# A change to a kernel

A Trainium2 kernel in raw Bass. Each change is traced through the code before it is run; then its result is given, and at the end why.

## The inputs

From the reference program:

~~~python
kernel_name = 'mk_cond_resid_d4_seqx_r4_582bd2'
~~~

The reference program's inputs, by name, type and shape:

~~~text
x: float32 [16, 256, 256]
condB_tauraws: float32 [16]
cond_256: float32 [16, 64]
condB_bn2: float32 [16]
cond_1024: float32 [16, 256]
itok_B_0_2: int32 [16]
fside_Bx8_0: float32 [16, 8]
condB_sharedgateprob: float32 [16]
itok_B_0_7: int32 [16]
L0_cond_tau_ctx: float32 []
L0_cond_Wg: float32 [256, 512]
L0_cond_bg: float32 [256]
L0_cond_Wn1: float32 [64, 256]
L0_cond_bn1: float32 [64]
L0_cond_Wsoma: float32 [256, 256]
L0_cond_bsoma: float32 [256]
L0_cond_Wtemp: float32 [256, 256]
L0_cond_btemp: float32 [256]
L0_cond_Wout: float32 [256, 256]
L0_cond_gamma: float32 [256]
L0_cond_beta: float32 [256]
L1_cond_W1: float32 [256, 64]
L1_cond_b1: float32 [64]
L1_cond_v: float32 [64]
L2_cond_Wg: float32 [8, 256, 1024]
L2_cond_Wu: float32 [8, 256, 1024]
L2_cond_Wd: float32 [8, 1024, 256]
L2_cond_Sg: float32 [256, 1024]
L2_cond_Su: float32 [256, 1024]
L2_cond_Sd: float32 [1024, 256]
L3_cond_W1: float32 [256, 1024]
L3_cond_b1: float32 [1024]
L3_cond_W2: float32 [1024, 192]
L3_cond_b2: float32 [192]
L3_cond_We: float32 [8, 1024, 64]
L3_cond_be: float32 [8, 64]
~~~

## The kernel

This version passes the check below. Parts that the changes do not touch are left out, as marked.

~~~python
from contextlib import ExitStack
import concourse.bass as bass
from concourse import mybir
P = 128
B, S, D = 16, 256, 256
T = B * S
DH = D // P
BB = 2
BT = BB * S
NBLK = T // BT
ND = 16
NE, F = 8, 1024
FC = F // P
PART, NSH = 64, 192
A = 64
HEAD = NE + 1
JOIN = [0, 9, 16, 20, 26, 30, 36, 40]
LAST = [j + NE for j in JOIN]
def members(k):
    return [b for b in range(NBLK) if JOIN[b] <= k <= LAST[b]]
HEAD_RUN = [k + 1 for k in LAST]
HEAD_RUN[-2] = HEAD_RUN[-1]
RUNS = []
# ... lines 24 to 27 left out
WSLOTS = 9
WROW = DH * P * 2 + D
NRAW = 3
LAG = 12.0
HROW = DH * P + NSH
FIRST_CUT = 23
BEHIND = 20
PIECES = 47
PRE = 7
NPRE = BB * PRE
PARTS = [(u, k) for u in range(NPRE) for k in range(4)]
EARLY = {29: 0, 32: 1, 37: 2, 43: 3}
DEPTH = 3
NACC = 4
NEG = -1e30
STEPS, CHUNKS = [], []
# ... lines 44 to 47 left out
UPS, CLOSES = [], []
# ... lines 49 to 51 left out
FIRST_USE = {n: min(i for i, st in enumerate(STEPS) if st[3] == n) for n in range(len(CHUNKS))}
LAST_USE = {n: max(i for i, st in enumerate(STEPS) if st[3] == n) for n in range(len(CHUNKS))}
FINAL_EXPERT = [max(i for i, st in enumerate(STEPS) if st[1] == b and st[0] != HEAD) for b in range(NBLK)]
FINAL_HEAD = [max(i for i, st in enumerate(STEPS) if st[1] == b) for b in range(NBLK)]
FIRST_PAIR = [min(i for i, st in enumerate(STEPS) if st[1] == b) for b in range(NBLK)]
def cut_after(n):
    return LAST_USE[n - WSLOTS] if n >= WSLOTS else None
def side_cost(b, j):
    if 7 <= j < 7 + ND:
        return 2.1
    if b == 0 and j in (1, 26, 30, 32, 45):
        return 0.0
    return {0: 1.3, 5: 1.0, 34: 1.7, 36: 1.4, 42: 1.5, 24: 0.0, 25: 0.0, 29: 0.0, 37: 0.0, 43: 0.0}.get(j, 0.7)
def step_budget(i):
    return 2.4 if FIRST_USE[STEPS[i][3]] == i else 3.4
ON_PE = {2, 3, 4, 5, 27, 31, 33, 38, 39, 41, 44, 46} | set(range(7, 7 + ND))
def order():
# ... lines 69 to 79 left out
        for _ in range((1 if j < 12 and s == 0 else 2) if 7 <= j < 7 + ND else 0):
# ... lines 81 to 103 left out
    res = {0: BB}
# ... lines 105 to 109 left out
    def piece():
        b, s, j = rest[made[0]]
        made[0] += 1
        out.append(("side", b, s, j))
        if j == PIECES - 1:
            res[b] = res.get(b, 0) + 1
        return side_cost(b, j)
    def back():
        i = queue.pop(0)
        out.append(("back", i))
        backs.add(i)
# ... lines 121 to 136 left out
    def pace(i):
        need = {b: sum(side_cost(x, j) for x, _, j in rest[made[0]:ready[b] + 1]) for b in range(NBLK)}
        given, most = 0.0, 0.0
        for k in range(i, len(STEPS)):
            if FIRST_PAIR[STEPS[k][1]] == k:
                most = max(most, need[STEPS[k][1]] / max(1.0, given - 18.0))
            given += step_budget(k)
        return min(1.1, most)
# ... lines 145 to 190 left out
                    credit -= piece()
                for n in range(begun, cut):
                    out.append(("cut_lo", n))
    out.append(("late", queue[-1]))
    while queue:
        back()
    return out
SIDE_PE = (["h1", "soma", "mod", "gate"] + [f"mix{d}" for d in range(ND)]
           + ["tgate", "proj", "var", "attn", "score", "xT", "probT", "pooled"])
SIDE_ACT = (["x_hi", "ctx_hi", "h1", "soma", "mod", "gate", "alpha",
             "t_hi", "tgate", "p_hi", "sq", "q_hi", "cen", "std", "attn", "exp", "xT", "probT"])
SIDE_DVE = (["ctx", "x_lo", "ctx_lo", "mod", "mod_hi", "modpair", "gated"]
            + [f"{what}{d}" for d in range(ND) for what in ("mul", "scan")]
            + ["t_lo", "prod", "p_lo", "q_lo", "rstd", "norm", "affine", "x1", "score",
               "max", "top", "xT_lo", "den", "rden", "prob", "probT_lo", "res"])
SIDE_POOL = [f"add{d}" for d in range(1, ND)]
SPLITS = {"x_hi", "ctx_hi", "t_hi", "p_hi", "q_hi", "x_lo", "ctx_lo", "t_lo", "p_lo", "q_lo", "xT_lo", "probT_lo"}
def stages_in(stages, s, b):
    if 1 <= b <= PRE and stages is not SIDE_DVE:
        return [x for x in stages if x not in ("h1", "soma", "mod")]
    if b:
        return stages
    plain = [x for x in stages if x not in SPLITS and not (s and x == "alpha")]
    if s == 0 and "soma" in plain:
        plain.remove("soma")
        plain.insert(plain.index("mix1" if "mix1" in plain else "alpha") + 1, "soma")
    return plain
def at(stages, s, b, name):
    return sum(len(stages_in(stages, s, x)) for x in range(b)) + stages_in(stages, s, b).index(name) + 1
SETUP_DVE = ["memsets", "mean", "alpha1", "alpha", "blmax", "bltop", "small", "row_sum", "blsum", "blend", "bias",
             "lo0", "lo4", "lo8"]
SETUP_POOL = ["row_mean", "centred", "typ", "t0", "t1", "t2", "cnt0", "cnt1", "sg", "ex", "row", "rows",
              "onehot"]
SETUP_ACT = ["tau", "blexp0", "blexp1", "hi0", "hi4", "hi8"]
def residual_stack_kernel(nc, xT, chunks, head_chunks, sidew, vec128, w64, penalties, ident, we_rows,
# ... lines 226 to 228 left out
    ALU, ACT = mybir.AluOpType, mybir.ActivationFunctionType
    AX = mybir.AxisListType.X
    ctx = ExitStack()
    with ctx:
        def sb(name, shape, dt=fp32):
            return ctx.enter_context(nc.sbuf_tensor(name, shape, dt))
        def sem(name):
            return ctx.enter_context(nc.semaphore(name))
        spots = []
        def cut_slot(name, i):
            spots.append(-(-nc.sbuf_base // 32) * 32)
            return sb(f"{name}{i}", [P, WROW], f32r)
# ... lines 241 to 248 left out
        def hidden(name, i):
            hid_spots.append(-(-nc.sbuf_base // 32) * 32)
            return sb(f"{name}{i}", [P, BT], f32r)
# ... lines 252 to 255 left out
        ema = [sb(f"ema{s}", [P, DH, S]) for s in range(BB)]
        gated = [sb(f"gated{s}", [P, DH, S]) for s in range(BB)]
        temporal = [sb(f"temporal{s}", [P, DH, S]) for s in range(BB)]
        trace = [[sb(f"trace{s}_{i}", [P, DH, S]) for i in range(3)] for s in range(BB)]
        soma = [sb(f"soma{s}", [P, DH, S]) for s in range(BB)]
        small = [sb(f"small{s}", [P, S]) for s in range(BB)]
        mod_pair = [sb(f"mod_pair{s}", [P, S], f32r) for s in range(BB)]
        stat = [sb(f"stat{s}", [P, S]) for s in range(BB)]
        one_hi = [sb(f"one_hi{s}", [P, DH, S], f32r) for s in range(BB)]
        one_lo = [sb(f"one_lo{s}", [P, DH, S], f32r) for s in range(BB)]
        two_hi = [sb(f"two_hi{s}", [P, DH, S], f32r) for s in range(BB)]
        two_lo = [sb(f"two_lo{s}", [P, DH, S], f32r) for s in range(BB)]
        free = spots[len(EARLY):WSLOTS] + spots[WSLOTS + len(EARLY):]
        pre_x = [nc.alloc_sbuf_tensor_at(f"pre_x{i}", [P, DH, S], fp32, offset=at_) for i, at_ in enumerate(free)]
        pre_soma = [nc.alloc_sbuf_tensor_at(f"pre_soma{i}", [P, DH * S], fp32, offset=at_)
# ... lines 271 to 273 left out
        soma_rows = nc.dram_tensor("soma_rows", (NPRE, P, DH * S), fp32, kind="Internal").ap()
        mod_rows = nc.dram_tensor("mod_rows", (NPRE, ND, S), fp32, kind="Internal").ap()
        top = [sb(f"top{s}", [P, 2]) for s in range(BB)]
        den = [sb(f"den{s}", [P, 2]) for s in range(BB)]
        NSPLIT = 10 * D + 2 * A
# ... lines 279 to 281 left out
        parts = acc[3][:, 1, S:S + 6 * B].rearrange("p (n b j) -> p n b j", n=3, b=B)
        def weight(at_, halves, width):
            plain = acc[at_ // (4 * D)][:].rearrange("p h t -> p (h t)")[:, at_ % (4 * D):at_ % (4 * D) + halves * width]
            return [t.rearrange("p (k e) -> p k e", k=halves) for t in (
                side_hi[:, at_:at_ + halves * width], side_lo[:, at_:at_ + halves * width], plain)]
# ... lines 287 to 308 left out
        alpha = sb("alpha", [P, ND + 1])
# ... lines 310 to 323 left out
        bank = [ctx.enter_context(nc.psum_tensor(f"bank{i}", [P, 512], fp32)) for i in range(6)]
        ps_gate, ps_up, ps_side = bank[0:2], bank[2:4], bank[4:6]
        ps_both = [p[:].rearrange("p (h t) -> p h t", h=2) for p in ps_side]
        lead_gate, lead_alpha, lead_mix = ps_up[1][:].rearrange("p (h t) -> p h t", h=2), ps_up[0], ps_gate
        ps_out = ctx.enter_context(nc.psum_tensor("ps_out", [P, DH, BT], fp32))
# ... lines 329 to 331 left out
        s_x = [[sem(f"x_in{s}_{i}") for i in range(2)] for s in range(BB)]
        s_we = [sem(f"we_in{i}") for i in range(2 * BB)]
        s_pen = [sem(f"penalty_in{s}") for s in range(BB)]
        s_prex = [sem(f"pre_x_in{i}") for i in range(len(pre_x))]
        s_store = [sem(f"pre_out{i}") for i in range(3)]
        s_back = [sem(f"pre_back{s}") for s in range(BB)]
        s_y = [sem(f"y_out{i}") for i in range(NACC)]
        su_dve, su_act, su_pe, su_pool = (sem(f"setup_{n}") for n in ("dve", "act", "pe", "pool"))
        l_pe, l_act, l_dve, l_pool = ([sem(f"lane{s}_{n}") for s in range(BB)] for n in ("pe", "act", "dve", "pool"))
        pre_pe, pre_act = sem("pre_pe"), sem("pre_act")
        s_wlo, s_whi, s_rhi, s_rlo = sem("w_lo"), sem("w_hi"), sem("res_hi"), sem("res_lo")
        s_gate, s_up, s_act, s_hid = sem("gate"), sem("up"), sem("activated"), sem("hidden")
        s_hhi, s_hlo, s_down, s_acc = sem("hidden_hi"), sem("hidden_lo"), sem("down"), sem("acc")
        s_half, s_acc0 = sem("down_half"), sem("acc_half")
        ORDER = order()
        SPLIT_AT = {}
# ... lines 348 to 350 left out
        HEAD_CUT = {}
# ... lines 352 to 354 left out
        def f(t):
            return t.bitcast(fp32)
        def su(stages, name):
            return stages.index(name) + 1
        def pe_at(s, b, name):
            return at(SIDE_PE, s, b, name)
        def act_at(s, b, name):
            return at(SIDE_ACT, s, b, name)
        def dve_at(s, b, name):
            return at(SIDE_DVE, s, b, name)
        def pool_at(s, b, name):
            return at(SIDE_POOL, s, b, name)
        def x_at(b):
            return 16 * (b // 2 + 1)
# ... lines 369 to 372 left out
        def _(sp):
            def load_x(b, s):
                q = b * BB + s
                sp.dma_start(x_in[s][b % 2][:], x_blk[:, :, q * S:(q + 1) * S]).then_inc(s_x[s][b % 2], 16)
            def fetch(n):
                if n >= len(CHUNKS):
                    return
                e, b, c = CHUNKS[n]
                if n >= NRAW:
                    sp.wait_ge(s_wlo, n - NRAW + 1)
                raw = w_raw[n % NRAW]
                if e == HEAD:
                    sp.dma_start(raw[:, 0:HROW], head_chunks[c]).then_inc(s_raw[n % NRAW], 16)
                else:
                    sp.dma_start(raw[:], chunks[e, c]).then_inc(s_raw[n % NRAW], 16)
            def load_pre(u):
                q = BB + u
                sp.dma_start(pre_x[u % len(pre_x)][:], x_blk[:, :, q * S:(q + 1) * S]).then_inc(s_prex[u % len(pre_x)], 16)
            def pre(u, k):
                if k == 2:
                    sp.wait_ge(pre_act, 3 * u + 2)
                    sp.dma_start(soma_rows[u], pre_soma[u % 3][:]).then_inc(s_store[u % 3], 16)
                elif k == 3:
                    sp.wait_ge(pre_act, 3 * u + 3)
                    sp.dma_start(mod_rows[u], pre_mod[u % 3][0:ND, :]).then_inc(s_store[u % 3], 16)
                    if u + len(pre_x) < NPRE:
                        load_pre(u + len(pre_x))
            def pre_back(b, s):
                u = (b - 1) * BB + s
                sp.wait_ge(l_dve[s], dve_at(s, b, "ctx"))
                sp.wait_ge(s_store[u % 3], 32 * (u // 3 + 1))
                sp.dma_start(soma[s][:].rearrange("p h t -> p (h t)"), soma_rows[u]).then_inc(s_back[s], 16)
                sp.dma_start(stat[s][0:ND, :], mod_rows[u]).then_inc(s_back[s], 16)
            load_x(0, 0)
            for i in (2, 0):
                sp.dma_start(stage[i], sidew[:, 4 * D * i:min(4 * D * (i + 1), NSPLIT)]).then_inc(s_sidew[i], 16)
            load_x(0, 1)
            sp.dma_start(stage[1], sidew[:, 4 * D:8 * D]).then_inc(s_sidew[1], 16)
            sp.dma_start(typ_i[:], types.partition_broadcast(P)).then_inc(s_route, 16)
            sp.dma_start(ge[:], gates.partition_broadcast(P)).then_inc(s_route, 16)
            sp.dma_start(sg[:, 0, :], shared_gate.partition_broadcast(P)).then_inc(s_route, 16)
            sp.dma_start(ex_i[:], experts.partition_broadcast(P)).then_inc(s_route, 16)
            sp.dma_start(be_sb, be_pad[:]).then_inc(s_late, 16)
            sp.dma_start(wa1_t[:].rearrange("p k a -> p (k a)"), sidew[:, NSPLIT:NSPLIT + 2 * P]).then_inc(s_late, 16)
            sp.dma_start(idn[:], ident[:]).then_inc(s_late, 16)
            for u in range(min(NPRE, len(pre_x))):
                load_pre(u)
# ... lines 420 to 446 left out
        def _(pe):
            mm = nc.tensor.matmul
            def plain_sum(out, pairs):
                for i, (w, x) in enumerate(pairs):
                    last = mm(out, w, x, start=i == 0, stop=i == len(pairs) - 1)
                return last
            def exact_sum(out, quads, start=True, stop=True, lone=True):
                for i, (wh, wl, xh, xl) in enumerate(quads):
                    end = stop and i == len(quads) - 1
                    mm(out, wh, xl, start=start and i == 0, stop=False, skip_group_check=not lone)
                    mm(out, wl, xh, start=False, stop=False, skip_group_check=not lone)
                    last = mm(out, wh, xh, start=False, stop=end, skip_group_check=not lone)
                return last
            def project(both, w, b, xs, halves=range(DH)):
                for h in halves:
                    c = slice(h * P, (h + 1) * P)
                    if b == 0:
                        last = plain_sum(both[:, h, :], [(w[2][:, k, c], x[0]) for k, x in enumerate(xs)])
                    else:
                        last = exact_sum(both[:, h, :], [(w[0][:, k, c], w[1][:, k, c], *x) for k, x in enumerate(xs)])
                return last
            def side(b, s, j):
# ... lines 469 to 492 left out
                elif j == 4:
                    if lead:
                        pe.wait_ge(s_sidew[0], 16)
                        pe.wait_ge(l_dve[s], dve_at(s, b, "ctx"))
                        project(lead_gate, wg, b, one + two, [0])
                    if b == 0:
                        pe.wait_ge(s_vec, 32)
                    pe.wait_ge(l_act[s], act_at(s, b, "h1" if lead else "soma"))
                    mm(ps[:, 0:S], wn2, sm[:], start=True, stop=True).then_inc(l_pe[s], 1)
                elif j == 5:
                    if b == 0:
                        pe.wait_ge(s_sidew[0], 16)
                        pe.wait_ge(l_dve[s], dve_at(s, b, "ctx"))
                    else:
                        pe.wait_ge(l_dve[s], dve_at(s, b, "ctx_lo"))
                    if lead:
                        last = project(lead_gate, wg, b, one + two, [1])
                    else:
                        if not ahead:
                            pe.wait_ge(l_act[s], act_at(s, b, "mod"))
                        last = project(both, wg, b, one + two)
                    last.then_inc(l_pe[s], 1)
                elif 7 <= j < 7 + ND:
                    d = j - 7
                    if d == 0:
                        if not lead:
                            pe.wait_ge(l_act[s], act_at(s, b, "alpha" if b else "gate"))
                        pe.wait_ge(l_dve[s], dve_at(s, b, "modpair"))
                        if b == 0:
                            pe.wait_ge(su_dve, su(SETUP_DVE, "small"))
                    elif not lead:
                        pe.wait_ge(l_dve[s], dve_at(s, b, f"scan{d - 1}" if b else f"mul{d - 1}"))
                    elif d > 1:
                        pe.wait_ge(l_dve[s], dve_at(s, b, f"mul{d - 2}"))
                    mm((lead_mix[d % 2] if lead else ps)[:, 0:S], sel[:, d:d + 1].broadcast_to([P, P]), mod_pair[s][:],
                       start=True, stop=True).then_inc(l_pe[s], 1)
                elif j == 27:
                    pe.wait_ge(l_dve[s], dve_at(s, b, f"scan{ND - 1}" if b == 0 else "t_lo"))
                    if b == 0:
                        pe.wait_ge(l_pool[s], pool_at(s, b, f"add{ND - 1}"))
                        pe.wait_ge(l_act[s], act_at(s, b, "soma"))
                    project(both, wtemp, b, tk).then_inc(l_pe[s], 1)
                elif j == 31:
                    pe.wait_ge(l_dve[s], dve_at(s, b, "prod" if b == 0 else "p_lo"))
                    pe.wait_ge(l_act[s], act_at(s, b, "tgate"))
                    if b == 0:
                        pe.wait_ge(su_pool, su(SETUP_POOL, "centred"))
                    project(both, wout, b, pk).then_inc(l_pe[s], 1)
                elif j == 33:
                    if b == 0:
                        pe.wait_ge(l_act[s], act_at(s, b, "sq" if lead else "cen"))
                        last = plain_sum((lead_mix[0] if lead else ps)[:, 0:S],
                                         [(f(mean_w[:]), gated[s][:, h, :]) for h in range(DH)])
# ... lines 546 to 606 left out
            def front(i):
                e, b, c, n = STEPS[i]
                k, slot = n % WSLOTS, b % 2
                if i == 0:
                    pe.wait_ge(pre_act, 3 * NPRE)
                if i == FIRST_USE[n]:
                    pe.wait_ge(s_wlo, n + 1)
                if c == 0:
                    pe.wait_ge(s_rlo, SPLIT_AT[b, "head" if e == HEAD else "experts"])
                if i > 1:
                    if STEPS[i - 2][0] == HEAD:
                        pe.wait_ge(s_act, i - 1)
                    else:
                        pe.wait_ge(s_hid, UPS[i - 2])
                def quads(at_):
                    cols = [slice(at_ + h * P, at_ + (h + 1) * P) for h in range(DH)]
                    return [(w_hi[k][:, cols[h]], w_lo[k][:, cols[h]], res_hi[slot][:, h, :], res_lo[slot][:, h, :])
                            for h in range(DH)]
                exact_sum(ps_gate[i % 2][:], quads(0)).then_inc(s_gate, 1)
                if e != HEAD:
                    exact_sum(ps_up[i % 2][:], quads(DH * P)).then_inc(s_up, 1)
            def back(i):
                e, b, c, n = STEPS[i]
                wh, wl = w_hi[n % WSLOTS], w_lo[n % WSLOTS]
                hi, lo = hid_hi[i % DEPTH], hid_lo[i % DEPTH]
                pe.wait_ge(s_hlo, i + 1)
                if c == 0 and CLOSES[i]:
                    pe.wait_ge(s_acc0, CLOSES[i])
                ends = {"start": c == 0, "stop": c == FC - 1}
                for h in range(DH):
                    if h and c == 0 and CLOSES[i]:
                        pe.wait_ge(s_acc, CLOSES[i])
                    if e != HEAD:
                        col = slice(2 * DH * P + h * P, 2 * DH * P + (h + 1) * P)
                        last = exact_sum(ps_out[:, h, :], [(wh[:, col], wl[:, col], hi[:], lo[:])], **ends)
                    elif h == 0:
                        col = slice(DH * P, (DH + 1) * P)
                        last = exact_sum(ps_out[:, 0, :], [(wh[:, col], wl[:, col], hi[:], lo[:])], **ends)
                    else:
                        for s in range(BB):
                            col, tok = slice((DH + 1 + s) * P, (DH + 2 + s) * P), slice(s * S, (s + 1) * S)
                            last = exact_sum(ps_out[:, 1, tok], [(wh[:, col], wl[:, col], hi[:, tok], lo[:, tok])],
                                             start=c == 0 and s == 0, stop=c == FC - 1, lone=False)
                    if h == 0 and c == FC - 1:
                        last.then_inc(s_half, 1)
                last.then_inc(s_down, 1)
# ... lines 653 to 667 left out
        def _(act):
# ... lines 669 to 688 left out
            def side(b, s, j):
                ps, both = ps_side[s], ps_both[s]
                X = x_in[s][b % 2]
# ... lines 692 to 711 left out
                elif j == 4:
                    if b == 0:
                        act.wait_ge(su_dve, su(SETUP_DVE, "small"))
                    act.wait_ge(l_pe[s], pe_at(s, b, "mod"))
                    activate(stat[s][0:ND, :], ps[0:ND, 0:S], ACT.Tanh, bias=bn2_half[:], scale=0.5).then_inc(l_act[s], 1)
                elif j == 5:
                    act.wait_ge(l_pe[s], pe_at(s, b, "gate"))
                    for h in range(DH):
                        last = activate(gated[s][:, h, :], (lead_gate if lead else both)[:, h, :], ACT.Tanh,
                                        bias=half128[:, h:h + 1], scale=0.5)
                    last.then_inc(l_act[s], 1)
                    if b == 0:
                        if s:
                            return
                        act.wait_ge(su_dve, su(SETUP_DVE, "alpha"))
                    act.wait_ge(l_act[s], act_at(s, b, "gate"))
                    activate(lead_alpha[:, 0:ND] if lead else ps[:, S:S + ND], alpha[:, 0:ND], ACT.Copy).then_inc(l_act[s], 1)
                elif j == 25 and b:
                    act.wait_ge(l_pool[s], pool_at(s, b, f"add{ND - 1}"))
                    activate(one_hi[s][:], temporal[s][:], ACT.Copy).then_inc(l_act[s], 1)
                elif j == 27:
                    act.wait_ge(l_pe[s], pe_at(s, b, "tgate"))
                    if b == 0:
                        act.wait_ge(l_pool[s], pool_at(s, b, f"add{ND - 1}"))
                    for h in range(DH):
# ... lines 737 to 739 left out
                elif j == 29 and b:
                    act.wait_ge(l_dve[s], dve_at(s, b, "prod"))
                    activate(two_hi[s][:], trace[s][0][:], ACT.Copy).then_inc(l_act[s], 1)
                elif j == 31:
                    act.wait_ge(l_pe[s], pe_at(s, b, "proj"))
                    activate(gated[s][:], both, ACT.Square, scale=0.5).then_inc(l_act[s], 1)
                    if b:
                        act.wait_ge(l_act[s], act_at(s, b, "sq"))
                        activate(one_hi[s][:], gated[s][:], ACT.Copy).then_inc(l_act[s], 1)
                    activate(ema[s][:], both, ACT.Copy, scale=0.5).then_inc(l_act[s], 1)
                    if lead:
                        activate(junk[:, 0:1], eps[:], ACT.Sqrt)
                elif j == 33:
                    act.wait_ge(l_pe[s], pe_at(s, b, "var"))
                    activate(stat[s][:], (lead_mix[0] if lead else ps)[:, 0:S], ACT.Sqrt, bias=eps[:]).then_inc(l_act[s], 1)
                    if lead:
                        activate(junk[:, 1:2], eps[:], ACT.Tanh)
                elif j == 38:
                    act.wait_ge(l_pe[s], pe_at(s, b, "attn"))
                    activate(small[s][0:A, :], ps[0:A, 0:S], ACT.Tanh, bias=ba1[0:A]).then_inc(l_act[s], 1)
                elif j == 41:
                    act.wait_ge(l_dve[s], dve_at(s, b, "top"))
                    score, prob = trace[s][0:2]
                    for jh in range(2):
# ... lines 764 to 766 left out
                    if lead:
                        activate(junk[:, 2:3], eps[:], ACT.Silu)
                    act.wait_ge(l_pe[s], pe_at(s, b, "xT"))
                    activate((gated if b == 0 else one_hi)[s][:], both, ACT.Copy).then_inc(l_act[s], 1)
                elif j == 44:
                    act.wait_ge(l_pe[s], pe_at(s, b, "probT"))
                    activate((soma if b == 0 else two_hi)[s][:], both, ACT.Copy).then_inc(l_act[s], 1)
            def cut(n):
                e, b, c = CHUNKS[n]
                k, raw = n % WSLOTS, w_raw[n % NRAW]
                act.wait_ge(s_raw[n % NRAW], 16 * (n // NRAW + 1))
                if cut_after(n) is not None:
                    act.wait_ge(s_down, cut_after(n) + 1)
                if e != HEAD:
                    last = activate(w_hi[k][:], raw[:], ACT.Copy)
                else:
                    we = [we_in[b % 2 * BB + s] for s in range(BB)]
                    if c == 0:
                        for s in range(BB):
                            act.wait_ge(s_we[b % 2 * BB + s], 16 * (b // 2 + 1))
                    activate(w_hi[k][:, 0:HROW], raw[:, 0:HROW], ACT.Copy)
                    activate(w_hi[k][:, HROW:HROW + PART], we[0][:, c * PART:(c + 1) * PART], ACT.Copy)
                    activate(w_hi[k][:, HROW + PART:HROW + 2 * PART], raw[:, HROW - PART:HROW], ACT.Copy)
                    last = activate(w_hi[k][:, HROW + 2 * PART:HROW + 3 * PART], we[1][:, c * PART:(c + 1) * PART], ACT.Copy)
                last.then_inc(s_whi, 1)
            def split(slot, b, kind):
                if kind == "head":
                    act.wait_ge(s_acc, CLOSES[FINAL_EXPERT[b]])
                else:
                    for s in range(BB):
                        act.wait_ge(l_dve[s], dve_at(s, b, "res"))
                    if b >= 2:
                        act.wait_ge(s_gate, FINAL_HEAD[b - 2] + 1)
                activate(res_hi[slot][:], acc[b % NACC][:], ACT.Copy).then_inc(s_rhi, 1)
            def front(i):
                e, b, c, n = STEPS[i]
                h = hid[i % 3]
                act.wait_ge(s_gate, i + 1)
                if i >= 3:
                    act.wait_ge(s_hlo, i - 2)
                if e == HEAD:
                    activate(h[:], ps_gate[i % 2][:], ACT.Gelu, bias=b1h[:, c:c + 1]).then_inc(s_act, 1)
                else:
                    activate(h[:], ps_gate[i % 2][:], ACT.Silu).then_inc(s_act, 1)
            def pre(u, k):
                if k == 0:
                    act.wait_ge(pre_pe, 3 * u + 1)
                    activate(pre_small[u % 2][0:A, :], ps_out[0:A, 1, 0:S], ACT.Gelu, bias=bn1[0:A]).then_inc(pre_act, 1)
                elif k == 2:
                    act.wait_ge(pre_pe, 3 * u + 2)
# ... lines 817 to 822 left out
                elif k == 3:
                    act.wait_ge(pre_pe, 3 * u + 3)
                    activate(pre_mod[u % 3][0:ND, :], lead_gate[0:ND, 0, :], ACT.Tanh, bias=bn2_half[:], scale=0.5).then_inc(pre_act, 1)
            def late(i):
                if i == 0:
                    for k in range(3):
                        act.wait_ge(s_store[k], 32 * len(range(k, NPRE, 3)))
                if STEPS[i][0] == HEAD:
                    act.wait_ge(s_act, i + 1)
                else:
                    act.wait_ge(s_hid, UPS[i])
                if i >= DEPTH:
                    act.wait_ge(s_down, i - DEPTH + 1)
                activate(hid_hi[i % DEPTH][:], hid[i % 3][:], ACT.Copy).then_inc(s_hhi, 1)
            act.dma_start(tau[:], taus.partition_broadcast(P)).then_inc(s_tau, 16)
            act.dma_start(bl[:], blendT[:]).then_inc(s_bl, 16)
            act.dma_start(c64[:], w64[:]).then_inc(s_vec, 16)
            act.dma_start(v128[:], vec128[:]).then_inc(s_vec, 16)
            act.wait_ge(s_tau, 16)
            activate(alpha[:], tau[:], ACT.Exp).then_inc(su_act, 1)
            for x in ORDER:
                if x[0] == "side":
# ... lines 845 to 851 left out
                elif x[0] == "split":
                    split(*x[1:])
                elif x[0] == "front":
                    front(x[1])
                elif x[0] == "late":
                    late(x[1])
        @block.vector
        def _(dve):
            V, TS, TT, STT = nc.vector, nc.vector.tensor_scalar, nc.vector.tensor_tensor, nc.vector.scalar_tensor_tensor
            def done(name):
                dve.wait_ge(su_dve, su(SETUP_DVE, name))
            def setup(j):
                if j == "part2":
                    dve.wait_ge(su_act, su(SETUP_ACT, "hi8"))
                    TT(side_lo[:, 8 * D:NSPLIT], stage[2], f(side_hi[:, 8 * D:NSPLIT]), ALU.subtract).then_inc(su_dve, 1)
                elif j == "blend":
                    dve.wait_ge(s_bl, 16)
                    V.tensor_reduce(bl_top[:], bl[:], AX, ALU.max).then_inc(su_dve, 1)
                    done("blmax")
                    TS(bl_top[:], bl_top[:], -1.0, None, ALU.mult).then_inc(su_dve, 1)
                elif j == "weights":
                    dve.wait_ge(s_vec, 32)
                    TS(half128[:, 0:2], bg, 0.5, None, ALU.mult)
                    TS(half128[:, 2:4], btemp, 0.5, None, ALU.mult)
                    TS(bn2_half[:], bn2, 0.5, None, ALU.mult)
                    V.tensor_copy(sel[:], sel_src).then_inc(su_dve, 1)
                    dve.wait_ge(s_sidew[2], 16)
                    V.tensor_reduce(row_sum[:], stage[2][:, 0:2 * D].rearrange("p (k e) -> p k e", k=2), AX,
# ... lines 880 to 895 left out
            def side(b, s, j):
# ... lines 897 to 901 left out
                def mine(name):
                    dve.wait_ge(l_dve[s], dve_at(s, b, name))
                if j == 0:
                    dve.wait_ge(s_x[s][b % 2], x_at(b))
# ... lines 906 to 911 left out
                elif j == 1 and b:
                    dve.wait_ge(l_act[s], act_at(s, b, "x_hi"))
                    TT(one_lo[s][:], X[:], f(one_hi[s][:]), ALU.subtract).then_inc(l_dve[s], 1)
                elif j == 2 and b:
                    dve.wait_ge(l_act[s], act_at(s, b, "ctx_hi"))
                    TT(two_lo[s][:], cen[:], f(two_hi[s][:]), ALU.subtract).then_inc(l_dve[s], 1)
                elif j == 5:
                    if 1 <= b <= PRE:
                        dve.wait_ge(s_back[s], 32 * b)
                    else:
                        dve.wait_ge(l_act[s], act_at(s, b, "mod"))
                    TS(mod, mod, 0.5, 1.0, ALU.mult, ALU.add).then_inc(l_dve[s], 1)
                    mine("mod")
                    V.tensor_copy(mod_pair[s][0:ND, :], mod).then_inc(l_dve[s], 1)
                    mine("mod_hi")
                    TT(mod_pair[s][32:32 + ND, :], mod, f(mod_pair[s][0:ND, :]), ALU.subtract).then_inc(l_dve[s], 1)
                elif j == 6:
                    dve.wait_ge(l_act[s], act_at(s, b, "gate"))
                    STT(gated[s][:], gated[s][:], 1.0, X[:], ALU.add, ALU.mult).then_inc(l_dve[s], 1)
                elif 7 <= j < 7 + ND:
                    d = j - 7
                    tr = trace[s][d % 3]
                    if d == 0:
                        mine("gated")
                    if d == 0 and b == 0:
                        done("blend")
                    if d > 3:
                        dve.wait_ge(l_pool[s], pool_at(s, b, f"add{d - 3}"))
                    dve.wait_ge(l_pe[s], pe_at(s, b, f"mix{d}"))
                    for h in range(DH):
                        last = STT(tr[:, h, :], gated[s][:, h, :], bl[:, h, d:d + 1],
                                   (lead_mix[d % 2] if lead else ps)[:, 0:S], ALU.mult, ALU.mult)
                    last.then_inc(l_dve[s], 1)
                    mine(f"mul{d}")
                    if d == 0:
                        dve.wait_ge(l_act[s if b else 0], act_at(s if b else 0, b, "alpha"))
                    decay = ps[:, S + d:S + d + 1] if b else lead_alpha[:, d:d + 1]
                    for h in range(DH):
                        last = V.tensor_tensor_scan((temporal[s] if d == 0 else tr)[:, h, :], decay.broadcast_to([P, S]),
                                                    tr[:, h, :], 0.0, ALU.mult, ALU.add)
                    last.then_inc(l_dve[s], 1)
                elif j == 26 and b:
                    dve.wait_ge(l_act[s], act_at(s, b, "t_hi"))
                    TT(one_lo[s][:], temporal[s][:], f(one_hi[s][:]), ALU.subtract).then_inc(l_dve[s], 1)
                elif j == 28:
                    dve.wait_ge(l_act[s], act_at(s, b, "tgate"))
                    STT(trace[s][0][:], trace[s][0][:], 1.0, soma[s][:], ALU.add, ALU.mult).then_inc(l_dve[s], 1)
                elif j == 30 and b:
                    dve.wait_ge(l_act[s], act_at(s, b, "p_hi"))
                    TT(two_lo[s][:], trace[s][0][:], f(two_hi[s][:]), ALU.subtract).then_inc(l_dve[s], 1)
                elif j == 32 and b:
                    dve.wait_ge(l_act[s], act_at(s, b, "q_hi"))
                    TT(one_lo[s][:], gated[s][:], f(one_hi[s][:]), ALU.subtract).then_inc(l_dve[s], 1)
                elif j == 34:
                    dve.wait_ge(l_act[s], act_at(s, b, "std"))
                    V.reciprocal(stat[s][:], stat[s][:]).then_inc(l_dve[s], 1)
                elif j == 35:
                    mine("rstd")
                    TT(cen[:], cen[:], stat[s][:].unsqueeze(1).broadcast_to([P, DH, S]), ALU.mult).then_inc(l_dve[s], 1)
                elif j == 36:
                    mine("norm")
# ... lines 973 to 975 left out
                    mine("affine")
                    TT(x1[:], cen[:], X[:], ALU.add).then_inc(l_dve[s], 1)
                elif j == 39:
                    dve.wait_ge(s_pen[s], 16 * (b + 1))
# ... lines 980 to 1011 left out
            def cut(n):
                e, b, c = CHUNKS[n]
                k, raw = n % WSLOTS, w_raw[n % NRAW]
                dve.wait_ge(s_whi, n + 1)
                def lo(cols, src):
                    return TT(w_lo[k][:, cols], src, f(w_hi[k][:, cols]), ALU.subtract)
                if e != HEAD:
                    last = lo(slice(0, WROW), raw[:])
                else:
                    we = [we_in[b % 2 * BB + s] for s in range(BB)]
                    lo(slice(0, HROW), raw[:, 0:HROW])
                    lo(slice(HROW, HROW + PART), we[0][:, c * PART:(c + 1) * PART])
                    lo(slice(HROW + PART, HROW + 2 * PART), raw[:, HROW - PART:HROW])
                    last = lo(slice(HROW + 2 * PART, HROW + 3 * PART), we[1][:, c * PART:(c + 1) * PART])
                last.then_inc(s_wlo, 1)
            def split(slot, b, kind):
                dve.wait_ge(s_rhi, split_no[0] + 1)
                split_no[0] += 1
                TT(res_lo[slot][:], acc[b % NACC][:], f(res_hi[slot][:]), ALU.subtract).then_inc(s_rlo, 1)
            split_no = [0]
            def front(i):
                if STEPS[i][0] != HEAD:
                    dve.wait_ge(s_act, i + 1)
                    dve.wait_ge(s_up, UPS[i])
                    h = hid[i % 3]
                    TT(h[:], h[:], ps_up[i % 2][:], ALU.mult).then_inc(s_hid, 1)
            def back(i):
                e, b, c, n = STEPS[i]
                if c < FC - 1:
                    return
                X = acc[b % NACC]
                if last_close.get(b):
                    dve.wait_ge(s_acc, last_close[b])
                last_close[b] = CLOSES[i]
                for h in range(DH):
                    if h == 0:
                        dve.wait_ge(s_half, CLOSES[i])
                    else:
                        dve.wait_ge(s_down, i + 1)
                    if e == HEAD and h == 0:
                        last = STT(X[:, 0, :], ps_out[:, 0, :], b2a, X[:, 0, :], ALU.add, ALU.add)
                    else:
                        for s in range(BB):
                            q, tok = b * BB + s, slice(s * S, (s + 1) * S)
                            if e == HEAD:
                                last = STT(X[:, 1, tok], ps_out[:, 1, tok], bias_b[:, q:q + 1], X[:, 1, tok], ALU.add, ALU.add)
                            else:
                                last = STT(X[:, h, tok], ps_out[:, h, tok], coef[:, e, q:q + 1],
                                           X[:, h, tok], ALU.mult, ALU.add)
                    if h == 0:
                        last.then_inc(s_acc0, 1)
                last.then_inc(s_acc, 1)
# ... lines 1064 to 1089 left out
        def _(pool):
            G, TT, TS, STT = (nc.gpsimd, nc.gpsimd.tensor_tensor, nc.gpsimd.tensor_scalar,
                              nc.gpsimd.scalar_tensor_tensor)
            def done(name):
                pool.wait_ge(su_pool, su(SETUP_POOL, name))
# ... lines 1095 to 1136 left out
            def gather(b, lanes):
                if b < 2:
                    done("rows")
                else:
                    pool.wait_ge(s_wlo, HEAD_CUT[b - 2] + 1)
                for s in lanes:
                    i, q = b % 2 * BB + s, b * BB + s
                    nc.gpsimd.indirect_dma_start(
                        out=we_in[i][:], out_offset=None, in_=we_rows[:],
                        in_offset=bass.IndirectOffsetOnAxis(ap=ex_row[:, q:q + 1], axis=0)).then_inc(s_we[i], 16)
# ... lines 1147 to 1162 left out
            def late(i):
                pool.wait_ge(s_hhi, i + 1)
                nc.gpsimd.tensor_tensor(hid_lo[i % DEPTH][:], hid[i % 3][:], f(hid_hi[i % DEPTH][:]),
                                        ALU.subtract).then_inc(s_hlo, 1)
# ... lines 1167 to 1180 left out
def kernel(**inputs):
# ... lines 1182 to 1185 left out
    def rows(w):
        k = w.shape[0] // P
        return np.ascontiguousarray(w.reshape(k, P, -1).transpose(1, 0, 2)).reshape(P, -1)
    def cols(v):
        return v.reshape(-1, P).T
    def wide(w):
        return np.concatenate([w, np.zeros((w.shape[0], P - w.shape[1]), w.dtype)], 1)
    def tall(w):
        return np.concatenate([w, np.zeros((P - w.shape[0], w.shape[1]), w.dtype)], 0)
    def chunk_rows(gate, up, down):
        first = [w.reshape(DH, P, FC, P).transpose(2, 1, 0, 3).reshape(FC, P, DH * P) for w in (gate, up)]
        return np.concatenate(first + [down.reshape(FC, P, D)], axis=2)
# ... lines 1198 to 1240 left out
    for name, arr in arrays.items():
        arr = np.ascontiguousarray(arr)
        maps[f"in_{name}"] = arr
        args.append(nc.dram_tensor(f"in_{name}", arr.shape, mybir.dt.from_np(arr.dtype), kind="ExternalInput").ap())
    args.append(nc.dram_tensor("out_yT", (D, T), mybir.dt.float32, kind="ExternalOutput").ap())
# ... lines 1246 to 1249 left out
~~~

## The check

Each version is built for the chip and then run in the instruction-level simulator with its race detector on. The run must end, and the outputs must be finite and agree with the reference within bounds. A version can fail by a data race, a semaphore race, a deadlock, NaN or inf, wrong values, a read of memory that it has not written, or a refusal by the build. The simulator fills memory that was never written with NaN and refuses most reads of bytes that still belong to an earlier tile. The race detector takes semaphore waits and drains, with what follows from them, as order. Queue order serves between TensorE's matmuls and transposes, except in the row-tile case below; on another engine it does not order a compute instruction's write after an earlier compute instruction's read, whatever the distance. It also counts as data races, when nothing orders them, two engines on one PSUM bank and 32-partition quadrant, reads included; two matmuls from different row tiles of one tiling mode into one bank and quadrant; and two Pool instructions in which different Q7 cores both read or both write the same 16 partitions, the cores being counted from each operand's start partition. A wait on an engine's compute instruction covers its earlier compute instructions. Most reads of SBUF or PSUM bytes last written under another tensor's name are refused, padding included.

## Change 1, to the kernel above

~~~diff
--- before.py
+++ after.py
@@ -194,11 +194,24 @@
     out.append(("late", queue[-1]))
     while queue:
         back()
-    return out
+    placed, front, piece_of = [], 0, {}
+    for x in out:
+        if x[0] == "front":
+            front = len(placed)
+        elif x[0] == "side":
+            _, b, s, j = x
+            if b and 7 <= j < 7 + ND:
+                k = max(front + 1, piece_of[s] + 1)
+                placed.insert(k, ("mix", b, s, j - 7))
+                piece_of = {lane: p + (p >= k) for lane, p in piece_of.items()}
+                front = k if k == front + 1 else front
+            piece_of[s] = len(placed)
+        placed.append(x)
+    return placed
 SIDE_PE = (["h1", "soma", "mod", "gate"] + [f"mix{d}" for d in range(ND)]
            + ["tgate", "proj", "var", "attn", "score", "xT", "probT", "pooled"])
-SIDE_ACT = (["x_hi", "ctx_hi", "h1", "soma", "mod", "gate", "alpha",
-             "t_hi", "tgate", "p_hi", "sq", "q_hi", "cen", "std", "attn", "exp", "xT", "probT"])
+SIDE_ACT = (["x_hi", "ctx_hi", "h1", "soma", "mod", "gate", "alpha"] + [f"mix{d}" for d in range(ND)]
+            + ["t_hi", "tgate", "p_hi", "sq", "q_hi", "cen", "std", "attn", "exp", "xT", "probT"])
 SIDE_DVE = (["ctx", "x_lo", "ctx_lo", "mod", "mod_hi", "modpair", "gated"]
             + [f"{what}{d}" for d in range(ND) for what in ("mul", "scan")]
             + ["t_lo", "prod", "p_lo", "q_lo", "rstd", "norm", "affine", "x1", "score",
@@ -206,11 +219,13 @@
 SIDE_POOL = [f"add{d}" for d in range(1, ND)]
 SPLITS = {"x_hi", "ctx_hi", "t_hi", "p_hi", "q_hi", "x_lo", "ctx_lo", "t_lo", "p_lo", "q_lo", "xT_lo", "probT_lo"}
 def stages_in(stages, s, b):
-    if 1 <= b <= PRE and stages is not SIDE_DVE:
+    if b and stages is SIDE_ACT:
         return [x for x in stages if x not in ("h1", "soma", "mod")]
     if b:
-        return stages
+        return [x for x in stages if x not in ("h1", "soma", "mod", "mod_hi", "modpair") and not x.startswith("mix")]
     plain = [x for x in stages if x not in SPLITS and not (s and x == "alpha")]
+    if stages is SIDE_ACT:
+        plain = [x for x in plain if not x.startswith("mix")]
     if s == 0 and "soma" in plain:
         plain.remove("soma")
         plain.insert(plain.index("mix1" if "mix1" in plain else "alpha") + 1, "soma")
@@ -259,8 +274,14 @@
         trace = [[sb(f"trace{s}_{i}", [P, DH, S]) for i in range(3)] for s in range(BB)]
         soma = [sb(f"soma{s}", [P, DH, S]) for s in range(BB)]
         small = [sb(f"small{s}", [P, S]) for s in range(BB)]
-        mod_pair = [sb(f"mod_pair{s}", [P, S], f32r) for s in range(BB)]
         stat = [sb(f"stat{s}", [P, S]) for s in range(BB)]
+        pair_spots = []
+        def row_slot(s, i):
+            if i == 0:
+                pair_spots.append(-(-nc.sbuf_base // 32) * 32)
+            return sb(f"mod_on{s}_{i}", [P, S])
+        mod_on = [[row_slot(s, i) for i in range(2)] + [stat[s]] for s in range(BB)]
+        mod_pair = [nc.alloc_sbuf_tensor_at(f"mod_pair{s}", [P, S], f32r, offset=at_) for s, at_ in enumerate(pair_spots)]
         one_hi = [sb(f"one_hi{s}", [P, DH, S], f32r) for s in range(BB)]
         one_lo = [sb(f"one_lo{s}", [P, DH, S], f32r) for s in range(BB)]
         two_hi = [sb(f"two_hi{s}", [P, DH, S], f32r) for s in range(BB)]
@@ -335,6 +356,7 @@
         s_prex = [sem(f"pre_x_in{i}") for i in range(len(pre_x))]
         s_store = [sem(f"pre_out{i}") for i in range(3)]
         s_back = [sem(f"pre_back{s}") for s in range(BB)]
+        s_on = [[sem(f"mod_on{s}_{i}_in") for i in range(3)] for s in range(BB)]
         s_y = [sem(f"y_out{i}") for i in range(NACC)]
         su_dve, su_act, su_pe, su_pool = (sem(f"setup_{n}") for n in ("dve", "act", "pe", "pool"))
         l_pe, l_act, l_dve, l_pool = ([sem(f"lane{s}_{n}") for s in range(BB)] for n in ("pe", "act", "dve", "pool"))
@@ -402,7 +424,6 @@
                 sp.wait_ge(l_dve[s], dve_at(s, b, "ctx"))
                 sp.wait_ge(s_store[u % 3], 32 * (u // 3 + 1))
                 sp.dma_start(soma[s][:].rearrange("p h t -> p (h t)"), soma_rows[u]).then_inc(s_back[s], 16)
-                sp.dma_start(stat[s][0:ND, :], mod_rows[u]).then_inc(s_back[s], 16)
             load_x(0, 0)
             for i in (2, 0):
                 sp.dma_start(stage[i], sidew[:, 4 * D * i:min(4 * D * (i + 1), NSPLIT)]).then_inc(s_sidew[i], 16)
@@ -512,16 +533,15 @@
                             pe.wait_ge(l_act[s], act_at(s, b, "mod"))
                         last = project(both, wg, b, one + two)
                     last.then_inc(l_pe[s], 1)
-                elif 7 <= j < 7 + ND:
+                elif b == 0 and 7 <= j < 7 + ND:
                     d = j - 7
                     if d == 0:
                         if not lead:
-                            pe.wait_ge(l_act[s], act_at(s, b, "alpha" if b else "gate"))
+                            pe.wait_ge(l_act[s], act_at(s, b, "gate"))
                         pe.wait_ge(l_dve[s], dve_at(s, b, "modpair"))
-                        if b == 0:
-                            pe.wait_ge(su_dve, su(SETUP_DVE, "small"))
+                        pe.wait_ge(su_dve, su(SETUP_DVE, "small"))
                     elif not lead:
-                        pe.wait_ge(l_dve[s], dve_at(s, b, f"scan{d - 1}" if b else f"mul{d - 1}"))
+                        pe.wait_ge(l_dve[s], dve_at(s, b, f"mul{d - 1}"))
                     elif d > 1:
                         pe.wait_ge(l_dve[s], dve_at(s, b, f"mul{d - 2}"))
                     mm((lead_mix[d % 2] if lead else ps)[:, 0:S], sel[:, d:d + 1].broadcast_to([P, P]), mod_pair[s][:],
@@ -727,6 +747,10 @@
                     act.wait_ge(l_act[s], act_at(s, b, "gate"))
                     activate(lead_alpha[:, 0:ND] if lead else ps[:, S:S + ND], alpha[:, 0:ND], ACT.Copy).then_inc(l_act[s], 1)
                 elif j == 25 and b:
+                    if b + 1 < NBLK:
+                        act.wait_ge(l_act[s], act_at(s, b, f"mix{ND - 1}"))
+                        spread(s, b + 1, 0)
+                        spread(s, b + 1, 1)
                     act.wait_ge(l_pool[s], pool_at(s, b, f"add{ND - 1}"))
                     activate(one_hi[s][:], temporal[s][:], ACT.Copy).then_inc(l_act[s], 1)
                 elif j == 27:
@@ -771,6 +795,22 @@
                 elif j == 44:
                     act.wait_ge(l_pe[s], pe_at(s, b, "probT"))
                     activate((soma if b == 0 else two_hi)[s][:], both, ACT.Copy).then_inc(l_act[s], 1)
+            def spread(s, b, d):
+                u = (b - 1) * BB + s
+                act.dma_start(mod_on[s][d % 3][:], mod_rows[u:u + 1, d, :].broadcast_to([P, S])).then_inc(s_on[s][d % 3], 16)
+            def mix(b, s, d):
+                k = d % 3
+                if d == 0:
+                    act.wait_ge(l_act[s], act_at(s, b, "alpha"))
+                    act.wait_ge(l_dve[s], dve_at(s, b - 1, "res"))
+                    spread(s, b, 2)
+                else:
+                    act.wait_ge(l_act[s], act_at(s, b, f"mix{d - 1}"))
+                    if d + 2 < ND:
+                        spread(s, b, d + 2)
+                    act.wait_ge(l_dve[s], dve_at(s, b, f"scan{d - 1}"))
+                act.wait_ge(s_on[s][k], 16 * ((ND // 3 + (k < ND % 3)) * (b - 1) + d // 3 + 1))
+                activate(ps_side[s][:, 0:S], mod_on[s][k][:], ACT.Copy, bias=1.0, scale=0.5).then_inc(l_act[s], 1)
             def cut(n):
                 e, b, c = CHUNKS[n]
                 k, raw = n % WSLOTS, w_raw[n % NRAW]
@@ -827,6 +867,9 @@
                 if i == 0:
                     for k in range(3):
                         act.wait_ge(s_store[k], 32 * len(range(k, NPRE, 3)))
+                    for s in range(BB):
+                        spread(s, 1, 0)
+                        spread(s, 1, 1)
                 if STEPS[i][0] == HEAD:
                     act.wait_ge(s_act, i + 1)
                 else:
@@ -855,6 +898,8 @@
                     front(x[1])
                 elif x[0] == "late":
                     late(x[1])
+                elif x[0] == "mix":
+                    mix(*x[1:])
         @block.vector
         def _(dve):
             V, TS, TT, STT = nc.vector, nc.vector.tensor_scalar, nc.vector.tensor_tensor, nc.vector.scalar_tensor_tensor
@@ -915,11 +960,8 @@
                 elif j == 2 and b:
                     dve.wait_ge(l_act[s], act_at(s, b, "ctx_hi"))
                     TT(two_lo[s][:], cen[:], f(two_hi[s][:]), ALU.subtract).then_inc(l_dve[s], 1)
-                elif j == 5:
-                    if 1 <= b <= PRE:
-                        dve.wait_ge(s_back[s], 32 * b)
-                    else:
-                        dve.wait_ge(l_act[s], act_at(s, b, "mod"))
+                elif j == 5 and b == 0:
+                    dve.wait_ge(l_act[s], act_at(s, b, "mod"))
                     TS(mod, mod, 0.5, 1.0, ALU.mult, ALU.add).then_inc(l_dve[s], 1)
                     mine("mod")
                     V.tensor_copy(mod_pair[s][0:ND, :], mod).then_inc(l_dve[s], 1)
@@ -937,14 +979,17 @@
                         done("blend")
                     if d > 3:
                         dve.wait_ge(l_pool[s], pool_at(s, b, f"add{d - 3}"))
-                    dve.wait_ge(l_pe[s], pe_at(s, b, f"mix{d}"))
+                    if b:
+                        dve.wait_ge(l_act[s], act_at(s, b, f"mix{d}"))
+                    else:
+                        dve.wait_ge(l_pe[s], pe_at(s, b, f"mix{d}"))
                     for h in range(DH):
                         last = STT(tr[:, h, :], gated[s][:, h, :], bl[:, h, d:d + 1],
                                    (lead_mix[d % 2] if lead else ps)[:, 0:S], ALU.mult, ALU.mult)
                     last.then_inc(l_dve[s], 1)
                     mine(f"mul{d}")
-                    if d == 0:
-                        dve.wait_ge(l_act[s if b else 0], act_at(s if b else 0, b, "alpha"))
+                    if d == 0 and b == 0:
+                        dve.wait_ge(l_act[0], act_at(0, b, "alpha"))
                     decay = ps[:, S + d:S + d + 1] if b else lead_alpha[:, d:d + 1]
                     for h in range(DH):
                         last = V.tensor_tensor_scan((temporal[s] if d == 0 else tr)[:, h, :], decay.broadcast_to([P, S]),
@@ -955,6 +1000,8 @@
                     TT(one_lo[s][:], temporal[s][:], f(one_hi[s][:]), ALU.subtract).then_inc(l_dve[s], 1)
                 elif j == 28:
                     dve.wait_ge(l_act[s], act_at(s, b, "tgate"))
+                    if b:
+                        dve.wait_ge(s_back[s], 16 * b)
                     STT(trace[s][0][:], trace[s][0][:], 1.0, soma[s][:], ALU.add, ALU.mult).then_inc(l_dve[s], 1)
                 elif j == 30 and b:
                     dve.wait_ge(l_act[s], act_at(s, b, "p_hi"))
~~~

### Trace

1. The diff, in order.
   - `order()`: a second pass copies `out` into `placed` and inserts `("mix", b, s, d)` for b >= 1.
   - `SIDE_ACT` gains mix0..mix15; `stages_in` drops h1/soma/mod/mod_hi/modpair/mix for later blocks outside ACT.
   - SBUF: new `mod_on{s}_0`, `mod_on{s}_1`, with `stat[s]` as third slot; `mod_pair` is laid over `mod_on{s}_0`.
   - Six semaphores `s_on[s][k]`.
   - SP: the DMA of `mod_rows` into `stat` goes.
   - PE: mix matmuls only for b == 0.
   - ACT: `spread` (DMA broadcast) and `mix` (Copy into `ps_side[s][:, 0:S]`); spreads also at j == 25 and in `late(0)`.
   - DVE: j == 5 only for block 0, mul waits on ACT, alpha wait only for block 0, `s_back` wait moved to j == 28 with value 16*b.

2. Do the stage counts match the increments? NBLK = 4096/512 = 8, so b = 1..7, all <= PRE = 7.
   - ACT for b >= 1: x_hi, ctx_hi, gate, alpha, mix0..15, t_hi onward. `alpha` is incremented for both lanes, since the early return is inside `if b == 0`.
   - PE for b >= 1 drops four stages plus mixes, and the PE branch is now `b == 0 and 7 <= j`.
   - DVE drops exactly the three increments of j == 5.
   - Block 0 ACT filters mixes before soma is reinserted, so soma still follows alpha in lane 0. PE block 0 keeps mix1 and inserts after it. SIDE_POOL names begin with "add" and stay.
   
   The counts agree.

3. Insertion indices. `k = max(front + 1, piece_of[s] + 1)`: a mix lands after lane s's previous piece and at or before the current end. Suppose front sits at 100, lane 0's piece at 97 and lane 1's at 103. Lane 0's next mix gets k = 101, lane 1's 103 becomes 104, and front becomes 101. Lane 1 then gets k = max(102, 105) = 105 and front stays. If k is past `front + 1`, no front index moves. Mix d therefore follows piece j-1 and precedes piece j, and mix d-1 lies before piece j-1. The order of the old items is unchanged.

4. Can mix d on ACT stall on something behind it?
   - It waits for scan{d-1} (DVE piece j-1, earlier in the list), for mix{d-1}, and for a DMA issued earlier on ACT.
   - Mix0 also waits for `res` of b-1, the lane's piece 46, which is earlier.
   - The inserted wait depends only on earlier list items, and no old ACT item was moved.
   
   `order` and the dispatch loops are partly left out, so that each engine walks the list in order rests on the visible ACT loop.

5. Could mix0 of block 1 come before `late(0)`, which issues `spread(s, 1, 0)`? The deciding lines of `order` are left out. What prints: the last `late(queue[-1])` comes after the loop over the steps, consistent with late trailing its front by a step. `pace` caps the rate at 1.1 against budgets of 2.4 or 3.4. Lane pieces 0, 1, 2, 5 and 6 of block 1 cost 1.3 + 2*0.7 + 1.0 + 0.7 = 4.4 each lane and must precede mix0. Nothing printed puts them before `late(0)`; a small doubt remains.

6. `s_on` values. Slot 0 receives d = 0,3,...,15: six per block. Slots 1 and 2 receive five each. The formula gives `16//3 + (k < 1)` = 6, 5, 5.
   - b = 1, d = 0: 16*(0+0+1) = 16.
   - b = 1, d = 15: 16*6 = 96.
   - b = 2, d = 0: 16*7 = 112.
   - b = 7, d = 14, k = 2: 16*(30+4+1) = 560, the total.
   
   Can two DMAs share one semaphore in flight? `spread(d+2)` goes to slot (d-1)%3 after waiting for mix{d-1}, which itself waited for that slot's previous full count. At d = 13 the spread is row 15 and at d = 14 none is issued. At j == 25 slots 0 and 1 were last consumed by mix15 and mix13, and the wait on mix15 covers both. Only one is outstanding per semaphore, so no different increments meet.

7. Overwrites by these DMAs. Slot 2 is `stat[s]`. DVE reads it for rstd and norm in b-1; mix0 waits for `res` of b-1, whose DVE stage follows both. Next block's std writes `stat` on ACT: it waits for PE var, which follows DVE t_lo, which follows mul14, which waited for ACT mix14. Reads of slot 2 are thus closed. The left-out parts of `side` could touch `stat`, but the printed uses are mod, std, rstd and norm.

8. `mod_pair` over `mod_on{s}_0`: 256*4 = 1024 bytes each, at `sbuf_base` rounded to 32, recorded as each i == 0 slot is made. PE reads it in block 0's mixes under the name `mod_pair`. The spread in `late(0)` comes after ACT's block 0 pieces, which waited for l_pe probT, later than PE mix15. The DMA then fills all 128 partitions and S columns under `mod_on{s}_0`, and only that name is read afterwards: DVE j == 5 and PE mixes are block 0 only. Slot 1 is likewise filled before mix1.

9. DRAM source. `mod_rows[u:u+1, d, :]` is [1, 256], broadcast to [128, 256]; u = (b-1)*2+s reaches 13, NPRE = 14. The first spreads sit after the three `s_store` waits for 32*5, 32*5, 32*4, which cover all stores of 14 units. `spread(s, b+1, ...)` is guarded by `b + 1 < NBLK`.

10. PSUM bank `ps_side[s]`: ACT now writes columns 0:256, DVE reads them in mul and reads decay in columns 256+d in scan, the same bank. Mix0 waits for alpha, hence the gate reads and the PE write are over. DVE mul d waits for mix d; scan d waits for mul d; mix d+1 waits for scan d. At the end PE tgate waits for DVE t_lo, after scan15. No ACT/DVE or ACT/PE overlap exists. The dropped alpha wait is implied by `l_act` >= mix0.

11. Operands and values. Input is fp32 SBUF, output fp32 PSUM, legal for ScalarE per the Trainium skill's PSUM page. `mod_rows` holds tanh, and 0.5*t + 1.0 is what the removed `TS` computed. The engine's affine is `func(scale*in + bias)` in the Trainium skill's ScalarE page; immediate scale and bias are named there. The body of `activate` is left out. Precision is not lowered, since the hi/lo pair is skipped.

12. Waits lost with the removed blocks. DVE's `s_back` at j == 5 moves to j == 28, ahead of the only printed later-block read of `soma`. One increment of 16 per block gives 16*b. The next soma DMA waits for ctx of b+1, after that read. DVE's later write of `one_lo` needs PE gate finished: j == 6 waits for ACT gate, which waited for PE gate. PE's old mix waits guarded only its matmuls and the bank.

13. Space: two KiB net per partition is added (4 KiB of slots less 2 KiB of `mod_pair`). The full total cannot be formed from the printed lines, though the visible tensors are large; a refusal is possible but not shown. Six semaphores against the 256 on the core, of which some are reserved, is minor.

14. Weighing: no printed line yields a fault. The riskiest new access is ACT's write to the `ps_side` bank beside DVE's scan, closed by `act.wait_ge(l_dve[s], dve_at(s, b, f"scan{d - 1}"))`. Remaining doubts are SBUF space and the unseen placement of `late(0)`. The forecast is that the version passes.

Verdict before the run: it passes the check (chance of passing: 79 in 100).

### Result

The version passed the check. It also gave the right result on a Trainium2 chip.

## Why change 1 passed

A near version failed with a data race:

~~~text
PsumBankConflict: PSUM bank conflict (core 0): Activation WRITE(bank4) and the earlier DVE READ(bank4) both use PSUM bank 4, partitions 0-31, and nothing orders them: the earlier instruction is DVE instruction #212 and engine Activation is only synchronized with DVE instructions through #210.
[cut]
~~~

From that version to this one:

~~~diff
--- before.py
+++ after.py
@@ -202,8 +202,8 @@
             _, b, s, j = x
             if b and 7 <= j < 7 + ND:
-                k = max(front, piece_of[s] + 1)
+                k = max(front + 1, piece_of[s] + 1)
                 placed.insert(k, ("mix", b, s, j - 7))
                 piece_of = {lane: p + (p >= k) for lane, p in piece_of.items()}
-                front += front > k
+                front = k if k == front + 1 else front
             piece_of[s] = len(placed)
         placed.append(x)
@@ -809,5 +809,5 @@
                     if d + 2 < ND:
                         spread(s, b, d + 2)
-                    act.wait_ge(l_dve[s], dve_at(s, b, f"mul{d - 1}"))
+                    act.wait_ge(l_dve[s], dve_at(s, b, f"scan{d - 1}"))
                 act.wait_ge(s_on[s][k], 16 * ((ND // 3 + (k < ND % 3)) * (b - 1) + d // 3 + 1))
                 activate(ps_side[s][:, 0:S], mod_on[s][k][:], ACT.Copy, bias=1.0, scale=0.5).then_inc(l_act[s], 1)
~~~

The easiest place to break was lane s's PSUM bank. ACT's `mix` writes `ps_side[s][:, 0:S]`, while DVE's scan d reads its decay from `ps[:, S + d:S + d + 1]`. The columns are disjoint but the bank and partitions are the same. The deciding rule, in the message, the stated check and the PSUM skill page, is that two engines on one bank and quadrant need an order whatever the columns.

`act.wait_ge(l_dve[s], dve_at(s, b, f"scan{d - 1}"))` gives that order. It holds mix d until the last DVE read of round d-1. DVE's mul d waits for `mix{d}`, scan d follows `mine(f"mul{d}")`, and mix 0 waits for `alpha` and the previous `res`.

The near version waited for `mul{d - 1}`. Its message has an Activation write on bank4, which is `ps_side[0]`, against DVE #212, with ACT synchronized only through #210. Mul and scan each issue two instructions, so #210 is likely the last of a mul and #212 the second half of the scan behind it. The changed insertion index in `order()` also differs. It moves the mix in the list but adds no wait, so it is likely not what cured the message.

The trace in hindsight. The forecast was right. Step 10 decided it: "mix d+1 waits for scan d", and step 14 named that same line as the riskiest access's guard.

Step 2 has one false count: "PE for b >= 1 drops four stages plus mixes". The new filter removes three names found in `SIDE_PE` (h1, soma, mod) plus sixteen mixes, and those three were already dropped for blocks 1 to 7. The conclusion that counts agree stands.

The `s_on` wait values (96, 112, 560), the 14 units over three store semaphores (5, 5, 4, two DMAs each) and the net 2 KiB recount correctly.

Steps 4, 5 and 8 rested on the left-out part of `order`, step 7 on left-out parts of `side`, step 11 on the unseen `activate`, and step 13 on an unformed total. The pass settles the doubts about space and about where `late(0)` falls for this build.

To carry over. When a PSUM write moves to another engine, make it wait for the last reader of that bank and quadrant, including reads of other columns such as a per-partition decay, and not merely for the reader of the bytes being overwritten.
